# A change to a kernel

A Trainium2 kernel in Tile for eight cores. Each change is traced through the code before it is run; then its result is given, and at the end why.

## The inputs

From the reference program:

~~~python
kernel_name = 'mk_conv_preact_d2_conv_nchw256_r4_3fde74'
~~~

The reference program's inputs, by name, type and shape, before any split over the cores:

~~~text
x: bfloat16 [32, 64, 56, 56]
L0_conv_w1: bfloat16 [32, 32, 3, 3]
L0_conv_w2: bfloat16 [32, 32, 3, 3]
L0_conv_g1: bfloat16 [32]
L0_conv_b1: bfloat16 [32]
L0_conv_g2: bfloat16 [64]
L0_conv_b2: bfloat16 [64]
L0_conv_g3: bfloat16 [32]
L0_conv_b3: bfloat16 [32]
L1_conv_dw_w: bfloat16 [64, 1, 3, 3]
L1_conv_dw_b: bfloat16 [64]
L1_conv_om_w: bfloat16 [216, 64]
L1_conv_om_b: bfloat16 [216]
L1_conv_vp_w: bfloat16 [64, 64]
L1_conv_vp_b: bfloat16 [64]
L1_conv_op_w: bfloat16 [64, 64]
~~~

## The kernel

This version passes the check below. Parts that the changes do not touch are left out, as marked.

~~~python
import numpy as np
import ml_dtypes
import concourse.bass as bass
import concourse.tile as tile
from concourse import mybir
from concourse.kernels.custom_comms.mesh import tile_mesh_allgather_device
from concourse.libnrt import PhysicalAddress
from concourse.replica_groups import get_dma_mask_from_physical, logical_to_physical_core_id
BF = mybir.dt.bfloat16
F32 = mybir.dt.float32
A = mybir.AluOpType
AF = mybir.ActivationFunctionType
ET = mybir.EngineType
GROUPS = [list(range(8))]
NPIX = 3136
EPS = 1e-5
CHUNKS = [[(0, 1), (1, 2), (3, 2), (5, 2)], [(0, 2), (2, 2), (4, 1), (5, 1), (6, 1)]]
SEM = (0, 0, 1, 1, 2, 3, 4, 5, 6)
PAIRS = {1: 0, 3: 2}
PAD = 58
PW = 56 + 2 * PAD
ROWS = (0, 9, 17, 25, 33, 41, 49, 56)
IDX = (0, 3, 4, 5, 8)
def input_shard_spec():
    return {"x": (("core_a", "core_b", "hbm"), None, None, None)}
def _consts():
    p = np.arange(128)
# ... lines 28 to 42 left out
    for qq in range(2):
        sel = n[:, None] == (2 * qq + mt)[None, :]
        mats.append(sel & (ca[:, None] == mc[None, :]))
        mats.append(sel & (cb[:, None] == mc[None, :]))
        mats.append(sel & (2 * ia[:, None] == mc[None, :]))
        mats.append(sel & (2 * ib[:, None] + 1 == mc[None, :]))
        mats.append(sel & (o4[:, None] == mc[None, :]))
    cb16 = np.concatenate([x.astype(np.float64) for x in mats], 1)
    o = np.arange(32)
# ... lines 52 to 60 left out
    cs = np.concatenate([x.astype(np.float64) for x in (ra, rb, r20, r21, sa, sb, s4)], 1)
    return cf, cb16.astype(ml_dtypes.bfloat16), cs.astype(ml_dtypes.bfloat16)
def kernel(tc, ins, outs):
    nc = tc.nc
    V, S, T, G = nc.vector, nc.scalar, nc.tensor, nc.gpsimd
# ... lines 66 to 72 left out
    lands = [[nc.dram_tensor(f"land{q}{k}", [8, 128, 8 * R * 56], BF) for k, (_, R) in enumerate(CHUNKS[q])] for q in range(2)]
    vds = [nc.dram_tensor(f"vpad{q}", [2, 60, 60 * 64], BF) for q in range(2)]
    def tt(o, a, b, op):
        V.tensor_tensor(out=o, in0=a, in1=b, op=op)
    def stt(o, a, s_, b, op0, op1):
        V.scalar_tensor_tensor(out=o, in0=a, scalar=s_, in1=b, op0=op0, op1=op1)
    with tc.tile_pool(name="const", bufs=1) as cp:
        CF = cp.tile([128, 256], F32, name="CF")
        CB = cp.tile([128, cb_np.shape[1]], BF, name="CB")
        CS = cp.tile([32, cs_np.shape[1]], BF, name="CS")
        PAIR, MSUM = CF[:, 0:128], CF[:, 128:256]
        ID = CB[:, 0:128]
        MASK = CB[:, 128:192]
        I2 = CB[:, 192:256]
        def PM(q, i):
            o = 256 + (q * 5 + i) * 128
            return CB[:, o : o + 128]
        DG = cp.tile([128, 9, 64], BF, name="DG")
        PAR = cp.tile([128, 8], F32, name="PAR")
        WOM = cp.tile([65, 3, 9, 8], BF, name="WOM")
        WV = cp.tile([128, 2, 8, 8], BF, name="WV")
        VB = cp.tile([1, 8, 8, 8], BF, name="VB")
        ONES = cp.tile([1, 128], BF, name="ONES")
        OPT = cp.tile([128, 2, 64], BF, name="OPT")
        DWB = cp.tile([128, 1], F32, name="DWB")
        HALF = cp.tile([128, 2, 2], F32, name="HALF")
        Xg = [cp.tile([128, 58, 60], BF, name=f"Xg{q}") for q in range(2)]
        Xn = [cp.tile([128, NPIX], BF, name=f"Xn{q}") for q in range(2)]
        Oq = [cp.tile([65, 49, 128], BF, name=f"O{q}") for q in range(2)]
        Vq = [cp.tile([128, 11, 704], BF, name="V0"), None]
        sSs = [cp.tile([128, 8, 64], BF, name=f"sS{i}") for i in range(2)]
        VBB = cp.tile([128, 64], F32, name="VBB")
        vss = {}
        FL = cp.tile([128, 9], F32, name="FL")
        FLS = cp.tile([128, 1], F32, name="FLS")
        FLA = cp.tile([128, 8], F32, name="FLA")
        ONEF = cp.tile([128, 1], F32, name="ONEF")
        FLJ = cp.tile([1, 8], F32, name="FLJ")
        FLI = cp.tile([1, 1], mybir.dt.int32, name="FLI")
        with tc.tile_pool(name="ph1", bufs=1) as pp, tc.tile_pool(name="tmp", bufs=2) as tp:
            W1a = pp.tile([128, 9, 64], BF, name="W1a")
            W1b = pp.tile([128, 9, 64], BF, name="W1b")
            W2a = pp.tile([128, 9, 64], BF, name="W2a")
            W2b = pp.tile([128, 9, 64], BF, name="W2b")
            Xa = pp.tile([128, NPIX], BF, name="Xa")
            Xb = pp.tile([128, NPIX], BF, name="Xb")
            w1s = pp.tile([32, 288], BF, name="w1s")
            w2s = pp.tile([32, 288], BF, name="w2s")
# ... lines 121 to 124 left out
            nc.gpsimd.dma_start(out=CB[:, 0:256], in_=cb_d[:, 0:256])
            for i, (Xt, base) in enumerate(((Xa, 0), (Xb, 16))):
                for c0, c1 in ((0, 1344), (1344, 3136)):
                    for d in range(2):
                        b0 = base + 8 * (d if i == 0 else 1 - d)
                        (nc.sync, nc.scalar)[d].dma_start(out=Xt[64 * d : 64 * d + 64, c0:c1], in_=xv[:, b0 : b0 + 8, c0:c1])
            ld = nc.sync.dma_start
            ld(out=w2s[:], in_=ins["L0_conv_w2"][:, :, :, :].rearrange("o i a b -> o (i a b)"))
            par = pp.tile([32, 8], BF, name="par")
# ... lines 134 to 137 left out
            omw = pp.tile([108, 2, 64], BF, name="omw")
            ld(out=omw[:], in_=ins["L1_conv_om_w"][:, :].rearrange("(s p) c -> p s c", s=2))
            omb = pp.tile([65, 216], BF, name="omb")
            ld(out=omb[64:65, :], in_=ins["L1_conv_om_b"][:].unsqueeze(0))
            vpw = pp.tile([64, 64], BF, name="vpw")
            ld(out=vpw[:], in_=ins["L1_conv_vp_w"][:, :])
            vpb = pp.tile([1, 64], BF, name="vpb")
            ld(out=vpb[:], in_=ins["L1_conv_vp_b"][:].unsqueeze(0))
            opw = pp.tile([64, 64], BF, name="opw")
            ld(out=opw[:], in_=ins["L1_conv_op_w"][:, :])
            dww = pp.tile([128, 9], BF, name="dww")
            dwb = pp.tile([128, 1], BF, name="dwb")
# ... lines 150 to 154 left out
            Sa = pp.tile([128, 58, 58], BF, name="Sa")
            Sb = pp.tile([128, 58, 58], BF, name="Sb")
# ... lines 157 to 162 left out
            def rpow(o, i, e):
                w = i.shape[1]
                V.tensor_scalar(out=o, in0=i, scalar1=EPS, scalar2=None, op0=A.add)
                G.tensor_tensor(out=o, in0=o, in1=HALF[:, 0 if e < 0 else 1, 0:w], op=A.pow)
            L1 = pp.tile([32, 9, 2, 4, 2, 8], BF, name="L1")
            L2 = pp.tile([32, 2, 9, 4, 2, 8], BF, name="L2")
# ... lines 169 to 173 left out
            def build(wps, dst, halves):
                p1 = wps.tile([128, 8, 64], F32, tag="wp1", bufs=2, name="wp1")
                p2 = wps.tile([128, 64], F32, tag="wp2", bufs=1, name="wp2")
                for t in range(9):
                    for d in range(2):
                        lt, r = halves(d, t)
                        o_ = p1[64 * d : 64 * d + 64, t, :] if t < 8 else p2[64 * d : 64 * d + 64, :]
                        T.matmul(o_, lhsT=lt, rhs=CS[:, r * 64 : r * 64 + 64], start=True, stop=True)
                V.tensor_tensor(out=dst[:, 0:8, :], in0=p1[:], in1=MASK.unsqueeze(1).to_broadcast([128, 8, 64]), op=A.mult)
                V.tensor_tensor(out=dst[:, 8, :], in0=p2[:], in1=MASK, op=A.mult)
            def l1(t, h):
                return L1[:, t, h].rearrange("o n q j -> o (n q j)")
            def l2(ab, t):
                return L2[:, ab, t].rearrange("o n q j -> o (n q j)")
            with tc.tile_pool(name="wps", bufs=1, space=bass.MemoryType.PSUM) as wps:
                build(wps, W1a, lambda d, t: (l1(t, d), 0))
                build(wps, W1b, lambda d, t: (l1(t, 1 - d), 1))
            NM = pp.tile([128, 2, 2], F32, name="NM")
            GS = pp.tile([128, 4], F32, name="GS")
            MG = pp.tile([128, 2], F32, name="MG")
            VG = pp.tile([128, 2], F32, name="VG")
            RG = pp.tile([128, 2], F32, name="RG")
            RI = pp.tile([128, 2], F32, name="RI")
            NEGM = pp.tile([128, 2], F32, name="NEGM")
            BS = pp.tile([128, 4], F32, name="BS")
            with tc.tile_pool(name="gps", bufs=1, space=bass.MemoryType.PSUM) as gps:
                jb = tp.tile([128, 1344], BF, tag="jb", bufs=1, name="jb")
                for i, Xt in enumerate((Xa, Xb)):
                    S.activation(out=jb[:], in_=Xt[:, 1792:3136], func=AF.Identity, scale=1.0 / NPIX, accum_out=BS[:, i : i + 1])
                    S.activation(out=jb[:], in_=Xt[:, 1792:3136], func=AF.Square, scale=1.0 / 56.0, accum_out=BS[:, 2 + i : 3 + i])
                for i, Xt in enumerate((Xa, Xb)):
                    nb = 4
                    bs = tp.tile([128, 7, 6], F32, tag="bs", name="bs")
# ... lines 207 to 213 left out
                gp = gps.tile([128, 4], F32, name="gp")
# ... lines 215 to 224 left out
            def sgn(St, k, src, bias, scale=1.0):
                S.activation(out=St[:, 1 + ROWS[k] : 1 + ROWS[k + 1], 1:57], in_=src.rearrange("p (y w) -> p y w", w=56), func=AF.Sign, bias=bias, scale=scale)
            RS = [slice(56 * ROWS[k], 56 * ROWS[k + 1]) for k in range(7)]
            for k in range(7):
                for i, (Xt, St) in enumerate(((Xa, Sa), (Xb, Sb))):
                    sgn(St, k, Xt[:, RS[k]], NEGM[:, i : i + 1])
            X1 = pp.tile([128, NPIX], F32, name="X1")
            X1b = pp.tile([128, NPIX], BF, name="X1b")
            AC = pp.tile([128, 3, 7], F32, name="AC")
            ST = pp.tile([128, 8], F32, name="ST")
            ALL = pp.tile([128, 8, 8], F32, name="ALL")
            tmp = pp.tile([128, 8], F32, name="tmp8")
            DM = pp.tile([128, 2], F32, name="DM")
            opp = pp.tile([64, 8, 8], BF, name="opp")
            dwf = pp.tile([128, 9], F32, name="dwf")
            Z = pp.tile([64, 960], BF, name="Z")
# ... lines 241 to 260 left out
            for q in range(2):
                for t in range(2):
                    for r0 in (0, 58):
                        ld(out=vds[q][t, r0 : r0 + 2, :].rearrange("r (a b) -> (r a) b", b=960), in_=Z[0:8, :])
                    flat = vds[q][t].rearrange("r c -> (r c)")
                    side = flat[1 * 3840 + 58 * 64 : 1 * 3840 + 58 * 64 + 57 * 3840].rearrange("(r c) -> r c", c=3840)[:, 0:256]
                    ld(out=side, in_=Z[0:57, 0:256])
            def prep_stats():
                tt(DM[:], NM[:, :, 0], MG[:], A.subtract)
                tt(ST[:, 2:3], DM[:, 0:1], RG[:, 0:1], A.mult)
                tt(ST[:, 1:2], DM[:, 1:2], RG[:, 1:2], A.mult)
                tt(tmp[:, 0:2], DM[:], DM[:], A.mult)
                tt(tmp[:, 0:2], tmp[:, 0:2], NM[:, :, 1], A.add)
                tt(tmp[:, 0:2], tmp[:, 0:2], RG[:], A.mult)
                tt(ST[:, 5:6], tmp[:, 0:1], RG[:, 0:1], A.mult)
                tt(ST[:, 4:5], tmp[:, 1:2], RG[:, 1:2], A.mult)
                tt(RM[:], RG[:], MG[:], A.mult)
            def prep_w2(wps):
                build(wps, W2a, lambda d, t: (l2(0, t), 2 + d))
                build(wps, W2b, lambda d, t: (l2(1, t), 2 + (1 - d)))
                pq = wps.tile([128, 8], F32, tag="wp2", bufs=1, name="pq")
                for lo, hi, sc in ((0, 1, 256), (1, 2, 384), (2, 4, 256), (4, 5, 384), (6, 8, 512)):
                    T.matmul(pq[:, lo:hi], lhsT=CS[:, sc : sc + 128], rhs=par[:, lo:hi], start=True, stop=True)
                V.tensor_copy(out=PAR[:, 0:5], in_=pq[:, 0:5])
                V.tensor_copy(out=PAR[:, 6:8], in_=pq[:, 6:8])
            def prep_om(wps):
                po = wps.tile([64, 2, 108], BF, tag="wm", bufs=1, name="po")
                for s in range(2):
                    T.transpose(po[:, s, :], omw[:, s, :], ID[0:108, 0:108])
                for src, p0, p1_ in ((po[:].rearrange("p s c -> p (s c)"), 0, 64), (omb[64:65, :], 64, 65)):
                    sv = src.rearrange("p (g j) -> p j g", j=27)
                    V.tensor_copy(out=WOM[p0:p1_, 0], in_=sv[:, 0:18:2, :])
                    V.tensor_copy(out=WOM[p0:p1_, 1], in_=sv[:, 1:18:2, :])
                    V.tensor_copy(out=WOM[p0:p1_, 2], in_=sv[:, 18:27, :])
                for t in range(9):
                    V.tensor_scalar(out=DG[:, t, :], in0=I2, scalar1=dwf[:, t : t + 1], scalar2=None, op0=A.mult)
            def prep_proj(wps):
                pv = wps.tile([64, 64], BF, tag="wm", bufs=1, name="pv")
# ... lines 299 to 302 left out
                pb = wps.tile([128, 64], F32, tag="wm", bufs=1, name="pb")
                T.matmul(pb[:], lhsT=ONES[:], rhs=vbv, start=True, stop=True)
                V.tensor_copy(out=VBB[:], in_=pb[:])
                pop = wps.tile([64, 64], BF, tag="wm", bufs=1, name="pop")
# ... lines 307 to 309 left out
            RM = pp.tile([128, 2], F32, name="RM")
            with tc.tile_pool(name="cps", bufs=4, space=bass.MemoryType.PSUM) as cps, tc.tile_pool(name="wps1", bufs=1, space=bass.MemoryType.PSUM) as wps:
# ... lines 312 to 315 left out
                def square1(s):
                    sq = tp.tile([128, 448], F32, tag="sq", name="sq")
                    S.activation(out=sq[:], in_=X1[:, 448 * s : 448 * s + 448], func=AF.Square, accum_out=AC[:, 1, s : s + 1])
                for s in range(7):
                    ps = cps.tile([128, 448], F32, tag="cv", name="ps")
# ... lines 321 to 325 left out
                    lk = tp.tile([128, 448], F32, tag="lk", name="lk")
                    S.mul(out=lk[:], in_=ps[:], mul=0.01)
                    V.scalar_tensor_tensor(out=X1[:, sl], in0=ps[:], scalar=1.0, in1=lk[:], op0=A.mult, op1=A.max, accum_out=AC[:, 0, s : s + 1])
                    jk = tp.tile([128, 448], F32, tag="jk", name="jk")
# ... lines 330 to 339 left out
            with tc.tile_pool(name="eps", bufs=1, space=bass.MemoryType.PSUM) as eps:
# ... lines 341 to 345 left out
                TT = pp.tile([128, 8], F32, name="TT")
                SA = pp.tile([128, 8], F32, name="SA")
                V.tensor_reduce(out=SA[:], in_=ALL[:].rearrange("p r f -> p f r"), op=A.add, axis=mybir.AxisListType.X)
                ep = eps.tile([128, 8], F32, name="ep")
                T.matmul(ep[:], lhsT=MSUM, rhs=SA[:], start=True, stop=True)
                V.tensor_copy(out=TT[:], in_=ep[:])
            c = lambda t_, i: t_[:, i : i + 1]
            D = pp.tile([128, 20], F32, name="D")
            KA, KX, GA, KB, GB, RAT, a1, s2b, cov, s2a, u0, u1, v1 = (c(D, i) for i in range(13))
            VE, SQ = D[:, 13:16], D[:, 16:19]
            g1, g2b, g2a, b2a, b2b, _, g3, b3 = (c(PAR, i) for i in range(8))
            def gpow(o, i):
                G.tensor_tensor(out=o, in0=i, in1=HALF[:, 0, 0 : i.shape[1]], op=A.pow)
# ... lines 359 to 374 left out
            U0 = tp.tile([128, 504], F32, tag="U", bufs=4, name="U")
# ... lines 376 to 384 left out
            def u3(k):
                if k > 0:
                    n = 56 * (ROWS[k + 1] - ROWS[k])
                    Us[k] = tp.tile([128, 504], F32, tag="U", bufs=4, name="U")
                    stt(Us[k][:, 0:n], X1[:, RS[k]], RAT, Xa[:, RS[k]], A.mult, A.add)
            def bin3(k):
                n = 56 * (ROWS[k + 1] - ROWS[k])
                sgn(Sb, k, Xb[:, RS[k]], GB, KB)
                sgn(Sa, k, Us[k][:, 0:n], GA, KX)
# ... lines 394 to 397 left out
            X4 = pp.tile([128, NPIX], BF, name="X4")
            AC4 = pp.tile([128, 2, 7], F32, name="AC4")
            ST4 = pp.tile([128, 2], F32, name="ST4")
            ALL4 = pp.tile([128, 8, 2], F32, name="ALL4")
            WR = [[pp.tile([128, 128], BF, name=f"WR{q}{i}") for i in range(4)] for q in range(2)]
            BH = pp.tile([128, 3, 2], BF, name="BH")
            def hilo(i, src):
                V.tensor_copy(out=BH[:, i, 0:1], in_=src)
                tt(BH[:, i, 1:2], src, BH[:, i, 0:1], A.subtract)
            def square4(s):
                sl = slice(448 * s, 448 * s + 448)
                sq = tp.tile([128, 448], F32, tag="sq", name="sq")
                if s % 2 == 0:
                    S.activation(out=sq[:], in_=X4[:, sl], func=AF.Square, accum_out=AC4[:, 1, s : s + 1])
                else:
                    V.scalar_tensor_tensor(out=sq[:], in0=X4[:, sl], scalar=1.0, in1=X4[:, sl], op0=A.mult, op1=A.mult, accum_out=AC4[:, 1, s : s + 1])
            def evac4(s, pss):
                sl = slice(448 * s, 448 * s + 448)
                lk = tp.tile([128, 448], F32, tag="lk", name="lk")
                S.copy(out=lk[:], in_=pss[1][:])
                tt(lk[:], pss[0][:], lk[:], A.add)
                V.scalar_tensor_tensor(out=X4[:, sl], in0=lk[:], scalar=0.01, in1=lk[:], op0=A.mult, op1=A.max, accum_out=AC4[:, 0, s : s + 1])
# ... lines 420 to 424 left out
            with tc.tile_pool(name="cps2", bufs=3, space=bass.MemoryType.PSUM) as cps:
                pss_s = []
                for s in range(7):
                    pss = [cps.tile([128, 448], F32, tag=f"cv{ab}", name=f"ps2{ab}") for ab in range(2)]
                    pss_s.append(pss)
                    for t in range(9):
                        dy, dx = t // 3, t % 3
                        for ab, (Wt, St) in enumerate(((W2a, Sa), (W2b, Sb))):
                            for g in range(2):
                                d = g if ab == 0 else 1 - g
                                T.matmul(pss[ab][64 * g : 64 * g + 64, :], lhsT=Wt[64 * d : 64 * d + 64, t, :], rhs=St[64 * d : 64 * d + 64, 8 * s + dy : 8 * s + dy + 8, dx : dx + 56], start=t == 0, stop=t == 8)
                    if s + 2 < 7:
# ... lines 437 to 455 left out
            A3 = pp.tile([128, 4], F32, name="A3")
            KQ = pp.tile([128, 2], F32, name="KQ")
            NM2 = cp.tile([128, 2, 2], F32, name="NM2")
            dps_cm = tc.tile_pool(name="dps", bufs=1, space=bass.MemoryType.PSUM)
            dps = dps_cm.__enter__()
            BANKS = {"acc": 4, "om": 2, "po": 1, "pt": 1}
            def bank(tag, shape, dt=F32):
                return dps.tile(shape, dt, tag=tag, bufs=BANKS[tag], name="b" + tag)
            psx = [[None] * 7, [None] * 7]
            def xmm(q, s, i):
                sl = slice(448 * s, 448 * s + 448)
                T.matmul(psx[q][s][:], lhsT=WR[q][i][:], rhs=(Xa, Xb, X1b, X4)[i][:, sl], start=i == 0, stop=i == 3)
            def xpre(s):
                psx[0][s] = bank(("acc", "acc", "acc", "acc", "om", "om", "po")[s], [128, 448])
                for i in range(3):
                    xmm(0, s, i)
            SA4 = pp.tile([128, 2], F32, name="SA4")
# ... lines 473 to 477 left out
            T4 = pp.tile([128, 2], F32, name="T4")
# ... lines 479 to 502 left out
            bss = [cp.tile([128, 7, 6], F32, name=f"bs{q}") for q in range(2)]
            def xevac(q, s):
                S.activation(out=Xn[q][:, 448 * s : 448 * s + 448], in_=psx[q][s][:], func=AF.Identity, bias=KQ[:, q : q + 1])
            def xstat(q, s):
                V.bn_stats(out=bss[q][:, s, :], in_=Xn[q][:, 448 * s : 448 * s + 448])
            GSQ = [cp.tile([128, 6], F32, name=f"gs{q}") for q in range(2)]
            def gn2a(q):
                gs = GSQ[q]
                V.bn_aggr(out=NM2[:, q, :], in_=bss[q][:].rearrange("p a b -> p (a b)"))
                V.tensor_copy(out=gs[:, 0:1], in_=NM2[:, q, 0:1])
                stt(gs[:, 1:2], gs[:, 0:1], gs[:, 0:1], NM2[:, q, 1:2], A.mult, A.add)
            def gn2b(q):
                gs = GSQ[q]
                gp = bank("pt", [128, 2])
                T.matmul(gp[:], lhsT=PAIR, rhs=gs[:, 0:2], start=True, stop=True)
                V.tensor_copy(out=gs[:, 2:4], in_=gp[:])
                tt(gs[:, 4:5], gs[:, 2:3], gs[:, 2:3], A.mult)
                stt(gs[:, 4:5], gs[:, 3:4], EPS, gs[:, 4:5], A.add, A.subtract)
                gpow(gs[:, 4:5], gs[:, 4:5])
            def gn2c(q):
                gs = GSQ[q]
                stt(gs[:, 5:6], gs[:, 2:3], -1.0, gs[:, 4:5], A.mult, A.mult)
                V.tensor_scalar(out=Xg[q][:, 1:57, 2:58], in0=Xn[q][:].rearrange("p (y w) -> p y w", w=56), scalar1=gs[:, 4:5], scalar2=gs[:, 5:6], op0=A.mult, op1=A.add)
            def value_mm(q, j4, eng, tag="om"):
                if j4 == 0:
                    vss[q] = cp.tile([112, 2, 30, 64], BF, tag="vs", name="vs")
                vs = vss[q]
                xin = Xg[q][:, 1:57, :].rearrange("p y (hf j) -> p (y hf) j", hf=2)
                nj = min(4, 30 - 4 * j4)
                ps = bank(tag, [128, 4, 2, 64])
                if eng is S:
                    T.matmul(ps[0:112, 0:nj], lhsT=ONES[:, 0:112], rhs=VB[:, 0 : 2 * nj].rearrange("p a c g -> p (a c g)"), start=True, stop=False)
                for j in range(nj):
                    T.matmul(ps[0:112, j], lhsT=xin[:, :, 4 * j4 + j], rhs=WV[:].rearrange("p t c g -> p (t c g)"), start=eng is V, stop=eng is V or j == nj - 1)
                o_ = vs[:, :, 4 * j4 : 4 * j4 + nj, :].rearrange("p t j c -> p j t c")
                if eng is S:
                    S.copy(out=o_, in_=ps[0:112, 0:nj])
                else:
                    tt(o_, ps[0:112, 0:nj], VBB[0:112, :].unsqueeze(1).unsqueeze(1).to_broadcast([112, nj, 2, 64]), A.add)
            def value_dma(q):
                vs, Vt = vss[q], Vq[q]
                for t in range(2):
                    for hf in range(2):
                        c0 = 2 - 2 * hf
                        nc.sync.dma_start(
                            out=vds[q][t, 2:58, 128 + hf * 28 * 64 : 128 + (hf + 1) * 28 * 64],
                            in_=vs[hf:112:2, t, c0 : c0 + 28].rearrange("p j c -> p (j c)"),
                        )
                for t in range(2):
                    for rb in range(8):
                        src = bass.AP(tensor=vds[q][t].tensor, offset=vds[q][t, 7 * rb, :].offset, ap=[[448, 8], [3840, 11], [1, 704]])
                        nc.sync.dma_start(out=Vt[64 * t + 8 * rb : 64 * t + 8 * rb + 8, :, :], in_=src)
            def dw_group(q, rp, engs, tag="om"):
                pss = [bank(tag, [128, 392]) for _ in range(2)]
                for tap in range(9):
                    dy, dx = tap // 3, tap % 3
                    for i in range(2):
                        rb = 2 * rp + i
                        for t in range(2):
                            T.matmul(pss[t][64 * i : 64 * i + 64, :], lhsT=DG[64 * t : 64 * t + 64, tap, :], rhs=Xg[q][64 * t : 64 * t + 64, 7 * rb + dy : 7 * rb + dy + 7, 1 + dx : 57 + dx], start=tap == 0, stop=tap == 8)
                for i in range(2):
                    rb = 2 * rp + i
                    for t in range(2):
                        o_ = Oq[q][0:64, :, 64 * t + 8 * rb : 64 * t + 8 * rb + 8].rearrange("p (y w) b -> p y b w", w=7)
                        i_ = pss[t][64 * i : 64 * i + 64, :].rearrange("p (y b w) -> p y b w", y=7, b=8)
                        if engs[t] is S:
                            S.activation(out=o_, in_=i_, func=AF.Identity, bias=DWB[64 * i : 64 * i + 64, :])
                        else:
                            engs[t].tensor_scalar(out=o_, in0=i_, scalar1=DWB[64 * i : 64 * i + 64, :], scalar2=None, op0=A.add)
            if True:
                for s in range(7):
                    xevac(0, s)
                    xstat(0, s)
                def xq1(s):
                    psx[1][s] = bank(("acc", "acc", "acc", "acc", "po", "acc", "acc")[s], [128, 448])
                    for i in range(4):
                        xmm(1, s, i)
                    xevac(1, s)
                gn2a(0)
                xq1(0)
                xq1(1)
                gn2b(0)
                xq1(2)
                xq1(3)
                gn2c(0)
                for i in range(4):
                    value_mm(0, 2 * i, V)
                    value_mm(0, 2 * i + 1, V)
                    if i < 3:
                        xq1(4 + i)
                    dw_group(0, i, (S, V), "acc")
                    for s in ((0, 1), (2, 3, 4), (5, 6), ())[i]:
                        xstat(1, s)
                value_dma(0)
                gn2a(1)
                gn2b(1)
            order_cm.__exit__(None, None, None)
        with tc.tile_pool(name="dcn", bufs=1) as dp, tc.tile_pool(name="dt", bufs=2) as dt_:
            Vq[1] = dp.tile([128, 11, 704], BF, name="V1")
            jobs = [(q, k, y0, R) for q in range(2) for k, (y0, R) in enumerate(CHUNKS[q])]
            NJ = len(jobs)
            OMs, Hs, Ps, ACC, OTs = {}, {}, {}, {}, {}
            def om_pair(ji, l, eng):
                q, kc, y0, R = jobs[ji]
                nl = 7 * R
                if l == 0:
                    OMs[ji] = dt_.tile([128, 27, nl, 8], BF, tag="OM", name="OM")
                OM = OMs[ji]
                w = min(2, nl - l)
                ps = bank("om", [128, 2, 216])
                for i in range(w):
                    T.matmul(ps[:, i, :], lhsT=Oq[q][:, 7 * y0 + l + i, :], rhs=WOM[:].rearrange("p a k g -> p (a k g)"), start=True, stop=True)
                o_, i_ = OM[:, :, l : l + w, :].rearrange("p k l g -> p l k g"), ps[:, 0:w, :].rearrange("p l (k g) -> p l k g", g=8)
                if eng is S:
                    S.copy(out=o_, in_=i_)
                else:
                    V.tensor_copy(out=o_, in_=i_)
            def hat_pieces(ji, eng=None):
                q, kc, y0, R = jobs[ji]
                f = 56 * R
                def view():
                    if ji not in Hs:
                        Hs[ji] = dt_.tile([128, 3, 2, 9 * f], BF, tag="H", bufs=2, name="H")
                    return Hs[ji][:].rearrange("p r t k -> p r (t k)"), OMs[ji][:, 0:18].rearrange("p k l g -> p (k l g)")
                def h1():
                    hv, omf = view()
                    S.activation(out=hv[:, 1], in_=omf, func=AF.Abs)
                def h4():
                    hv, omf = view()
                    S.activation(out=hv[:, 1], in_=hv[:, 1], func=AF.Identity, scale=-1.0, bias=ONEF[:])
                def h0():
                    hv, omf = view()
                    if eng is None:
                        S.activation(out=hv[:, 0], in_=omf, func=AF.Relu, scale=-1.0)
                    else:
                        eng.tensor_scalar(out=hv[:, 0], in0=omf, scalar1=-1.0, scalar2=0.0, op0=A.mult, op1=A.max)
                def h2():
                    hv, omf = view()
                    if eng is None:
                        S.activation(out=hv[:, 2], in_=omf, func=AF.Relu)
                    else:
                        eng.tensor_scalar(out=hv[:, 2], in0=omf, scalar1=0.0, scalar2=None, op0=A.max)
                return (h1, h0, h2) if eng is not None else (h1, h0, h2, h4)
            def far(ji):
                f = 56 * jobs[ji][3]
                jk = dt_.tile([128, 18 * f], BF, tag="jk", bufs=1, name="jk")
                S.activation(out=jk[:], in_=Hs[ji][:, 1].rearrange("p t k -> p (t k)"), func=AF.Relu, scale=-1.0, accum_out=FL[:, ji : ji + 1])
            def hats(ji, eng=None):
                for fn in hat_pieces(ji, eng):
                    fn()
            def coefs(ji):
                q, kc, y0, R = jobs[ji]
                f = 56 * R
                us = R / 2.0
                OM, H = OMs[ji], Hs[ji]
                mk = OM[:, 18:27].rearrange("p k l g -> p (k l g)")
                hv = H[:].rearrange("p r t k -> p r (t k)")
                P = dt_.tile([128, 3, 3, 3, 3 * f], BF, tag="P", name="P")
                HM = dt_.tile([128, 3, 9 * f], BF, tag="HM", bufs=1, name="HM")
                Pf = P[:].rearrange("p r dy s k -> p (r dy) (s k)")
                Pg = Pf.rearrange("p a (i f) -> p a i f", f=f)
                Ps[ji] = Pg
                def pk(r):
                    tt(
                        P[:, r].rearrange("p dy s k -> p s dy k"),
                        HM[:, r, :].rearrange("p (dy k) -> p dy k", dy=3).unsqueeze(1).to_broadcast([128, 3, 3, 3 * f]),
                        H[:, :, 1, :].rearrange("p s (dy k) -> p s dy k", dy=3),
                        A.mult,
                    )
                def by(d0, d1, s0, s1, i0, i1, st):
                    tt(Pg[:, d0:d1, i0:i1:st, :], Pg[:, d0:d1, i0:i1:st, :], Pg[:, s0:s1, i0:i1:st, :], A.add)
                L = [] if ji >= 3 else [(0.6, lambda: V.tensor_scalar(out=hv[:, 1], in0=hv[:, 1], scalar1=-1.0, scalar2=1.0, op0=A.mult, op1=A.add))]
                L.append((1.6, lambda: tt(HM[:], H[:, :, 0, :], mk.unsqueeze(1).to_broadcast([128, 3, 9 * f]), A.mult)))
                L += [(1.6, lambda r=r: pk(r)) for r in range(3)]
                L.append((1.1, lambda: tt(Pf[:, :, 3 * f : 5 * f], Pf[:, :, 3 * f : 5 * f], Pf[:, :, f : 3 * f], A.add)))
                L.append((1.1, lambda: tt(Pf[:, :, 4 * f : 6 * f], Pf[:, :, 4 * f : 6 * f], Pf[:, :, 6 * f : 8 * f], A.add)))
                for a_ in ((3, 5, 1, 3), (4, 6, 6, 8)):
                    for b_, w in (((0, 9, 4), 0.4), ((3, 6, 2), 0.3)):
                        L.append((w, lambda a_=a_, b_=b_: by(*a_, *b_)))
                return [(d * us, fn) for d, fn in L]
            def epilogue(ji, cc):
                q, kc, y0, R = jobs[ji]
                accs = ACC[ji]
                xnv = Xn[q][:].rearrange("p (b y w) -> p b y w", y=7, w=56)
                sTs = {}
                def e1(r):
                    if r == 0:
                        OTs[ji] = dt_.tile([128, 8, R, 56], BF, tag="OT", name="OT")
                    S.copy(out=sSs[r][:, 0:7, :].rearrange("p a b -> p (a b)"), in_=accs[r][:])
                def e2(r):
                    pt = bank("pt", [128, 4, 128], BF)
                    for i in range(4):
                        T.transpose(pt[:, i, :], sSs[r][:, 2 * i : 2 * i + 2, :].rearrange("p a b -> p (a b)"), ID)
                    sTs[r] = dt_.tile([128, 4, 128], BF, tag="sT", name="sT")
                    S.copy(out=sTs[r][:], in_=pt[:])
                def e3(r):
                    po = bank("po", [128, 7, 64])
                    T.matmul(po[:], lhsT=ID, rhs=xnv[:, :, y0 + r, :].rearrange("p b (c w) -> p w b c", w=7), start=True, stop=False)
                    for t in range(2):
                        for l2_ in range(2):
                            ns = 4 - l2_
                            T.matmul(po[64 * t : 64 * t + 64, l2_:7:2, :], lhsT=OPT[:, l2_, :], rhs=sTs[r][:, 0:ns, 64 * t : 64 * t + 64], start=False, stop=(l2_ == 1))
                    S.copy(out=OTs[ji][:, :, r, :].rearrange("p b (c w) -> p w b c", w=7), in_=po[:].rearrange("p w (b c) -> p w b c", b=8))
                first = {a: b for b, a in PAIRS.items()}
                def send():
                    OT = OTs[ji]
                    land = lands[q][kc]
                    otf = OT[:].rearrange("p b r w -> p (b r w)")
                    ov = out[:, :, :, :].rearrange("(k q t) c (b y) w -> q k (t c) b y w", q=2, t=2, b=8)[q]
                    sem = cc.sems[SEM[ji]]
                    for arm in tc.SwitchCoreId([ET.Pool, ET.SP], n=128):
                        rank = arm.logical % 8
                        base = arm.logical - rank
                        phys = [logical_to_physical_core_id(base + r_, arm.node_id_4) for r_ in range(8)]
                        if rank == 0:
                            cc.wait_entry_barrier(synchronizes=[land[:]])
                            tot = sum(bin(get_dma_mask_from_physical(phys[r_], phys[0])).count("1") for r_ in range(1, 8))
                            if ji in first:
                                cc.wait_inc(sem, 2 * tot, acquire=[land[:], lands[0][first[ji]][:]])
                            elif ji not in PAIRS:
                                cc.wait_inc(sem, tot, acquire=[land[:]])
                            nc.sync.dma_start(out=ov[0][:, :, y0 : y0 + R, :], in_=OT[:])
                            nc.sync.dma_start(out=ov[1:8][:, :, :, y0 : y0 + R, :].rearrange("k c b y w -> k c b (y w)"), in_=land[1:8].rearrange("k c (b m) -> k c b m", b=8))
                        else:
                            pa = PhysicalAddress.from_phys(phys[0], node_id=arm.node_id_4)
                            cc.remote_dma(land[rank], otf, remote_sem=sem, pid=pa.pnc, routing_id=pa.rid, dma_engine_mask=get_dma_mask_from_physical(phys[rank], phys[0]))
                st = [lambda r=r: e1(r) for r in range(R)] + [lambda r=r: e2(r) for r in range(R)] + [lambda r=r: e3(r) for r in range(R)]
                return st, send
            def period(ji, cl, side):
                q, kc, y0, R = jobs[ji]
                Pg = Ps[ji]
                Vr = Vq[q][:].rearrange("p r (w c g) -> p r w c g", c=8, g=8)
                ACC[ji] = accs = [bank("acc", [128, 448]) for _ in range(R)]
                C = sum(d for d, _ in cl)
                dv, dg = 0.1 + 0.24 * R, 0.1 + 0.87 * R
                npool = 8 if ji == 0 else int((C + 25 * dv) / (dv + dg))
                nd = 25 - npool
                state = {"n": 0}
                def prod(eng, ip):
                    d = state["n"]
                    state["n"] += 1
                    Dy, Dx = d // 5, d % 5
                    pr = dt_.tile([128, R, 7, 8, 8], BF, tag=f"pr{ip}", bufs=(5, 3)[ip], name="pr")
                    cfv = Pg[:, IDX[Dy], IDX[Dx], :].rearrange("p (r w g) -> p r w g", r=R, w=7).unsqueeze(3).to_broadcast([128, R, 7, 8, 8])
                    eng.tensor_tensor(out=pr[:], in0=Vr[:, y0 + Dy : y0 + Dy + R, Dx : Dx + 7], in1=cfv, op=A.mult)
                    for r in range(R):
                        T.matmul(accs[r][:], lhsT=ID, rhs=pr[:, r].rearrange("p w c g -> p (w c g)"), start=d == 0, stop=d == 24)
                ev = []
                t, ct, ci = 0.0, 0.0, 0
                for i in range(nd):
                    t += dv
                    ev.append((t, lambda: prod(V, 0)))
                    while ci < len(cl) and (i == nd - 1 or ct + 0.5 * cl[ci][0] <= 1.1 * C * (i + 1) / nd):
                        t += cl[ci][0]
                        ct += cl[ci][0]
                        ev.append((t, cl[ci][1]))
                        ci += 1
                ev += [(dg * (j + 1), lambda: prod(G, 1)) for j in range(npool)]
                ev += side
                for _, fn in sorted(ev, key=lambda e: e[0]):
                    fn()
            def flag():
                ps = bank("om", [128, 8])
                T.matmul(ps[0:1, :], lhsT=ONEF[:], rhs=FLA[:], start=True, stop=True)
                S.activation(out=FLJ[:], in_=ps[0:1, :], func=AF.Identity, accum_out=FLS[0:1, :])
                S.activation(out=FLI[:], in_=FLS[0:1, :], func=AF.Sign)
            with tc.collective(replica_groups=GROUPS, shared_outs=[l_[:] for ls in lands for l_ in ls] + [FLA[:]], sems=8, alternate_barrier_sems=True) as cc:
              with tc.manual_schedule(engines={ET.PE, ET.DVE, ET.Activation, ET.Pool, ET.SP}):
                for l in range(0, 7 * jobs[0][3], 2):
                    om_pair(0, l, (S, V)[(l // 2) % 2])
                hats(0, V)
                cl = coefs(0)
                for l in range(0, 7 * jobs[1][3], 2):
                    om_pair(1, l, S)
                for _, fn in cl[:2]:
                    fn()
                gn2c(1)
                for _, fn in cl[2:5]:
                    fn()
                hats(1, V)
                for _, fn in cl[5:]:
                    fn()
                dw_group(1, 0, (S, S), "acc")
                dw_group(1, 1, (S, S), "om")
                for ji in range(NJ):
                    R = jobs[ji][3]
                    side = []
                    if ji > 0:
                        st, send = epilogue(ji - 1, cc)
                        dt = 1.4 if R == 2 else 0.7
                        for i, fn in enumerate(st):
                            side.append((0.3 + dt * i, fn))
                        if ji - 1 in PAIRS.values():
                            held = send
                        else:
                            if ji - 1 in PAIRS:
                                side.append((0.3 + dt * (len(st) + 0.4), held))
                            side.append((0.3 + dt * (len(st) + 0.5), send))
                    if ji + 2 < NJ:
                        t0, dt = (0.5, 0.9) if ji == 0 else (1.0, 1.4)
                        for i, l in enumerate(range(0, 7 * jobs[ji + 2][3], 2)):
                            side.append((t0 + dt * i, lambda l=l, ji=ji: om_pair(ji + 2, l, S)))
                        hp = hat_pieces(ji + 2, V if ji == 0 else None)
                        if ji == 0:
                            side.append((8.9, lambda: far(0)))
                        elif ji == 1:
                            side.append((10.9, lambda: far(1)))
                        for i, fn in enumerate(hp):
                            side.append(((9.0, 9.1, 9.2)[i] if ji == 0 else 11.0 + 1.7 * i, fn))
                    if ji > 0 and ji + 1 < NJ:
                        side.append((3.0, lambda ji=ji: far(ji + 1)))
                    if ji == 0:
                        for i in range(4):
                            side.append((9.5 + 1.2 * i, lambda i=i: value_mm(1, i, S)))
                    if ji == 1:
                        for i in range(4):
                            side.append((0.4 + 1.4 * i, lambda i=i: value_mm(1, 4 + i, S)))
                        side.append((7.0, lambda: value_dma(1)))
                        side.append((8.0, lambda: dw_group(1, 2, (S, S))))
                        side.append((12.0, lambda: dw_group(1, 3, (S, S))))
                    if ji == NJ - 2:
                        side.append((5.0, lambda: V.tensor_reduce(out=FLS[:], in_=FL[:], op=A.add, axis=mybir.AxisListType.X)))
                        side.append((5.01, lambda: cc.remote_dma_broadcast_einops(FLA[:], FLS[:], remote_sem=cc.sems[7], repeat="R p f -> S p (R f)")))
                    if ji == NJ - 1:
                        side.append((5.0, lambda: cc.wait_inc(cc.sems[7], 16, acquire=[FLA[:]])))
                        side.append((5.5, flag))
                    period(ji, coefs(ji + 1) if ji + 1 < NJ else [], side)
                st, send = epilogue(NJ - 1, cc)
                for fn in st:
                    fn()
                send()
        def slow():
            vbig = nc.dram_tensor("vbig", [2, PW, PW * 64], BF)
            red = nc.dram_tensor("red", [1, 256], F32)
            kdr = nc.dram_tensor("kdr", [1, 1], F32)
            mine = nc.dram_tensor("mine", [2, 128, NPIX], BF)
            every = nc.dram_tensor("every", [8, 2, 128, NPIX], BF)
            NK = 9 * 392
            with tc.tile_pool(name="slow", bufs=1) as sp:
                OMF = sp.tile([128, 27, 49, 8], F32, name="OMF")
                HY = sp.tile([128, NK], F32, name="HY")
                HX = sp.tile([128, NK], F32, name="HX")
                CO = sp.tile([128, 392], F32, name="CO")
                VD = sp.tile([128, 7, 448], BF, name="VD")
                SA_ = sp.tile([128, NPIX], F32, name="SACC")
                DYT = sp.tile([128, 1], F32, name="DYT")
                DXT = sp.tile([128, 1], F32, name="DXT")
                MX = sp.tile([128, 2], F32, name="MX")
                MR = sp.tile([1, 256], F32, name="MR")
                KI = sp.tile([1, 1], mybir.dt.int32, name="KI")
                KF = sp.tile([1, 2], F32, name="KF")
                KB_ = sp.tile([128, 1], F32, name="KB_")
                sT = sp.tile([128, 4, 128], BF, name="sTs")
                py = OMF[:, 0:9].rearrange("p k l g -> p (k l g)")
                px = OMF[:, 9:18].rearrange("p k l g -> p (k l g)")
                mk = OMF[:, 18:27].rearrange("p k l g -> p (k l g)")
                pyx = OMF[:, 0:18].rearrange("p k l g -> p (k l g)")
                Zb = HY[:].bitcast(BF)
                for q in range(2):
                    V.memset(HY[:], 0.0)
                    flat = vbig[:, :, :].rearrange("t r c -> (t r c)").rearrange("(i p c) -> i p c", p=128, i=8)
                    for i in range(8):
                        nc.sync.dma_start(out=flat[i], in_=Zb[:, 0 : 2 * PW * PW // 16])
                    nc.sync.dma_start(out=vbig[:, PAD : PAD + 56, PAD * 64 : (PAD + 56) * 64], in_=vds[q][:, 2:58, 128 : 128 + 3584])
                    for l in range(49):
                        ps = bank("om", [128, 216])
                        T.matmul(ps[:], lhsT=Oq[q][:, l, :], rhs=WOM[:].rearrange("p a k g -> p (a k g)"), start=True, stop=True)
                        V.tensor_copy(out=OMF[:, :, l, :], in_=ps[:].rearrange("p (k g) -> p k g", g=8))
                    for k in range(9):
                        for i, d in ((k, k // 3 - 1), (9 + k, k % 3 - 1)):
                            if d:
                                V.tensor_scalar(out=OMF[:, i], in0=OMF[:, i], scalar1=float(d), scalar2=None, op0=A.add)
                    V.tensor_reduce(out=MX[:, 0:1], in_=pyx, op=A.max, axis=mybir.AxisListType.X)
                    V.tensor_reduce(out=MX[:, 1:2], in_=pyx, op=A.min, axis=mybir.AxisListType.X)
                    V.tensor_scalar(out=MX[:, 1:2], in0=MX[:, 1:2], scalar1=-1.0, scalar2=None, op0=A.mult)
                    nc.sync.dma_start(out=red[:, :].rearrange("o (p f) -> (o p) f", f=2), in_=MX[:])
                    nc.sync.dma_start(out=MR[:], in_=red[:, :])
                    V.tensor_reduce(out=KF[:, 0:1], in_=MR[:], op=A.max, axis=mybir.AxisListType.X)
                    V.tensor_scalar(out=KI[:], in0=KF[:, 0:1], scalar1=56.0, scalar2=1.5, op0=A.min, op1=A.add)
                    V.tensor_scalar(out=KF[:, 1:2], in0=KI[:], scalar1=-1.0, scalar2=None, op0=A.mult)
                    nc.sync.dma_start(out=kdr[:, :], in_=KF[:, 1:2])
                    nc.sync.dma_start(out=KB_[:], in_=kdr[0:1, :].to_broadcast([128, 1]))
                    kv = nc.values_load(KI[:], min_val=1, max_val=PAD)
                    V.memset(SA_[:], 0.0)
                    V.tensor_copy(out=DYT[:], in_=KB_[:])
                    with tc.For_i(PAD - kv, PAD + 1 + kv, 1) as iy:
                        V.tensor_scalar(out=HY[:], in0=py, scalar1=DYT[:], scalar2=None, op0=A.subtract)
                        S.activation(out=HY[:], in_=HY[:], func=AF.Abs)
                        V.tensor_scalar(out=HY[:], in0=HY[:], scalar1=-1.0, scalar2=1.0, op0=A.mult, op1=A.add)
                        stt(HY[:], HY[:], 0.0, mk, A.max, A.mult)
                        V.tensor_copy(out=DXT[:], in_=KB_[:])
                        with tc.For_i(PAD - kv, PAD + 1 + kv, 1) as ix:
# ... lines 895 to 912 left out
                    OTF = VD[:].rearrange("p r c -> p (r c)").rearrange("p (b r w) -> p b r w", b=8, r=7)
# ... lines 914 to 936 left out
~~~

## The check

Each version is built for the chip and then run in the instruction-level simulator with its race detector on. The run must end, and the outputs must be finite and agree with the reference within bounds. A version can fail by a data race, a semaphore race, a deadlock, NaN or inf, wrong values, a read of memory that it has not written, or a refusal by the build. The simulator fills memory that was never written with NaN and refuses most reads of bytes that still belong to an earlier tile. Tile gives a tile its slot at its first write; tiles of one tag take their slots in the order in which the code first writes them, while other ready work may be reordered; a deadlock over slots is found when the kernel is built. The race detector takes semaphore waits and drains, with what follows from them, as order. Queue order serves between TensorE's matmuls and transposes, except in the row-tile case below; on another engine it does not order a compute instruction's write after an earlier compute instruction's read, whatever the distance. It also counts as data races, when nothing orders them, two engines on one PSUM bank and 32-partition quadrant, reads included; two matmuls from different row tiles of one tiling mode into one bank and quadrant; and two Pool instructions in which different Q7 cores both read or both write the same 16 partitions, the cores being counted from each operand's start partition. A wait on an engine's compute instruction covers its earlier compute instructions. Most reads of SBUF or PSUM bytes last written under another tensor's name are refused, padding included.

## Change 1, to the kernel above

~~~diff
--- before.py
+++ after.py
@@ -642,7 +642,7 @@
                         S.activation(out=hv[:, 2], in_=omf, func=AF.Relu)
                     else:
                         eng.tensor_scalar(out=hv[:, 2], in0=omf, scalar1=0.0, scalar2=None, op0=A.max)
-                return (h1, h0, h2) if eng is not None else (h1, h0, h2, h4)
+                return (h1, h0, h2) if ji < 4 else (h1, h0, h2, h4)
             def far(ji):
                 f = 56 * jobs[ji][3]
                 jk = dt_.tile([128, 18 * f], BF, tag="jk", bufs=1, name="jk")
@@ -671,7 +671,7 @@
                     )
                 def by(d0, d1, s0, s1, i0, i1, st):
                     tt(Pg[:, d0:d1, i0:i1:st, :], Pg[:, d0:d1, i0:i1:st, :], Pg[:, s0:s1, i0:i1:st, :], A.add)
-                L = [] if ji >= 3 else [(0.6, lambda: V.tensor_scalar(out=hv[:, 1], in0=hv[:, 1], scalar1=-1.0, scalar2=1.0, op0=A.mult, op1=A.add))]
+                L = [] if ji >= 4 else [(0.6, lambda: V.tensor_scalar(out=hv[:, 1], in0=hv[:, 1], scalar1=-1.0, scalar2=1.0, op0=A.mult, op1=A.add))]
                 L.append((1.6, lambda: tt(HM[:], H[:, :, 0, :], mk.unsqueeze(1).to_broadcast([128, 3, 9 * f]), A.mult)))
                 L += [(1.6, lambda r=r: pk(r)) for r in range(3)]
                 L.append((1.1, lambda: tt(Pf[:, :, 3 * f : 5 * f], Pf[:, :, 3 * f : 5 * f], Pf[:, :, f : 3 * f], A.add)))
@@ -735,7 +735,7 @@
                 ACC[ji] = accs = [bank("acc", [128, 448]) for _ in range(R)]
                 C = sum(d for d, _ in cl)
                 dv, dg = 0.1 + 0.24 * R, 0.1 + 0.87 * R
-                npool = 8 if ji == 0 else int((C + 25 * dv) / (dv + dg))
+                npool = 13 if ji == 0 else int((C + 25 * dv) / (dv + dg))
                 nd = 25 - npool
                 state = {"n": 0}
                 def prod(eng, ip):
@@ -799,27 +799,30 @@
                                 side.append((0.3 + dt * (len(st) + 0.4), held))
                             side.append((0.3 + dt * (len(st) + 0.5), send))
                     if ji + 2 < NJ:
-                        t0, dt = (0.5, 0.9) if ji == 0 else (1.0, 1.4)
-                        for i, l in enumerate(range(0, 7 * jobs[ji + 2][3], 2)):
-                            side.append((t0 + dt * i, lambda l=l, ji=ji: om_pair(ji + 2, l, S)))
+                        R2 = jobs[ji + 2][3]
+                        t0, dt = (0.4, 0.9) if ji == 0 else (0.4, 1.1)
+                        npair = (7 * R2 + 1) // 2
+                        for i in range(npair):
+                            side.append((t0 + dt * i, lambda l=2 * i, ji=ji: om_pair(ji + 2, l, S)))
+                        th = t0 + dt * npair
                         hp = hat_pieces(ji + 2, V if ji == 0 else None)
-                        if ji == 0:
-                            side.append((8.9, lambda: far(0)))
-                        elif ji == 1:
-                            side.append((10.9, lambda: far(1)))
+                        if ji < 2:
+                            side.append((th - 0.01, lambda ji=ji: far(ji)))
                         for i, fn in enumerate(hp):
-                            side.append(((9.0, 9.1, 9.2)[i] if ji == 0 else 11.0 + 1.7 * i, fn))
+                            side.append((th + (0.1 if ji == 0 else 0.9 * R2) * i, fn))
                     if ji > 0 and ji + 1 < NJ:
-                        side.append((3.0, lambda ji=ji: far(ji + 1)))
+                        side.append((15.0 if R == 2 else 7.0, lambda ji=ji: far(ji + 1)))
                     if ji == 0:
+                        side.append((10.0, lambda: dw_group(1, 2, (S, S))))
+                    if ji == 1:
+                        side.append((5.5, lambda: dw_group(1, 3, (S, S))))
+                    if ji == 2:
                         for i in range(4):
-                            side.append((9.5 + 1.2 * i, lambda i=i: value_mm(1, i, S)))
-                    if ji == 1:
+                            side.append((9.0 + 2.2 * i, lambda i=i: value_mm(1, i, S)))
+                    if ji == 3:
                         for i in range(4):
-                            side.append((0.4 + 1.4 * i, lambda i=i: value_mm(1, 4 + i, S)))
+                            side.append((1.0 + 1.5 * i, lambda i=i: value_mm(1, 4 + i, S)))
                         side.append((7.0, lambda: value_dma(1)))
-                        side.append((8.0, lambda: dw_group(1, 2, (S, S))))
-                        side.append((12.0, lambda: dw_group(1, 3, (S, S))))
                     if ji == NJ - 2:
                         side.append((5.0, lambda: V.tensor_reduce(out=FLS[:], in_=FL[:], op=A.add, axis=mybir.AxisListType.X)))
                         side.append((5.01, lambda: cc.remote_dma_broadcast_einops(FLA[:], FLS[:], remote_sem=cc.sems[7], repeat="R p f -> S p (R f)")))
~~~

### Trace

1. The hunks in order.
 - `hat_pieces` omits `h4` for `ji < 4` instead of whenever `eng` is given. This touches H row 1.
 - `coefs` puts the VectorE `1 - |x|` piece in for `ji` up to 3, formerly 2. It writes H row 1.
 - `npool` for job 0 goes from 8 to 13. This touches tags `pr0` (5 slots), `pr1` (3 slots) and an `acc` bank.
 - In the side list, om pairs start at 0.4 and hats at `th`. `far(0)` and `far(1)` move to `th - 0.01`, and `far(ji + 1)` goes from 3.0 to 15.0 or 7.0. This touches tags OM, H and jk, the `om` banks and FL.
 - `dw_group(1, 2)` moves to period 0 and `dw_group(1, 3)` to 5.5 of period 1. `value_mm(1, ...)` moves to periods 2 and 3, and `value_dma(1)` to period 3. This touches Oq[1], the `vs` tile, vds[1] and Vq[1].

2. Jobs by hand. CHUNKS gives R = 1, 2, 2, 2 for jobs 0 to 3 (q = 0) and R = 2, 2, 1, 1, 1 for jobs 4 to 8 (q = 1), so NJ = 9. Period ji multiplies for job ji, runs `coefs(ji + 1)` and prepares om and hats for ji + 2.

3. Does each H row 1 become `1 - |x|` exactly once? Jobs 0, 1 and 2 pass V, run h1, h0, h2, and get the VectorE piece in coefs. Job 3 is prepared in period 1 with `eng` None. It now returns three pieces, and `[] if ji >= 4` gives it the VectorE piece. Jobs 4 to 8 run h4 and get no piece. The two thresholds agree: one conversion each, before `pk(r)` reads `H[:, :, 1, :]`.

4. Period 0 with `npool = 13`: `nd = 12`. C for coefs(1) is 0.6 + 1.6 + 4.8 + 2.2 + 1.4 = 10.6, and the `i == nd - 1` clause empties `cl` on the last trip. 12 + 13 = 25 calls, so d runs 0 to 24, with `start=d == 0` first and `stop=d == 24` last in emission order, whichever engine made the product. Each `pr` is consumed by its matmul in the same call, so a slot's release always precedes its next user in code order. In period 2, int(25.1 / 2.42) = 10, as with the former C of 10.0. The count holds.

5. Are om pairs complete before hats? For R2 = 2, npair = (14 + 1) // 2 = 7, l = 0, 2, ..., 12; for R2 = 1, npair = 4, l = 0, 2, 4, 6, with `w = min(2, nl - l)` = 1 at the last. The lambda binds `l=2 * i`. Period 0: pairs at 0.4 to 5.8, far(0) at 6.69, hats(2) at 6.7, 6.8, 6.9. Period 1: pairs to 7.0, far(1) at 8.09, hats(3) at 8.1, 9.9, 11.7. Period 2: h4 of job 4 at 8.1 + 5.4 = 13.5. All three end inside their own period.

6. Slots of OM and H, two each. OMs[2] takes job 0's slot at 0.4 of period 0; job 0's hats and its HM product with `mk` were written before period 0. Hs[2] at 6.7 follows far(0) at 6.69, the last reader of Hs[0]; Hs[3] at 8.1 follows far(1) at 8.09. For a later one, far(3) runs at 15.0 of period 2, while Hs[5], its successor, is first written in period 3. No first write precedes the last reader in code order, so no slot cycle forms.

7. Does om for job 4 see all of Oq[1]? It reads `Oq[q][:, 7 * y0 + l + i, :]`, all 128 columns, from 0.4 of period 2. Groups 0 and 1 are emitted before the loop, group 2 at 10.0 of period 0 and group 3 at 5.5 of period 1. Every block of columns has its writer first. The groups use the two `om` banks and evacuate on ScalarE in the same call, just as om_pair does, so bank reuse is a tracked release.

8. Value path for q = 1. `value_mm(1, 0..3)` run at 9.0, 11.2, 13.4, 15.6 of period 2, where j4 = 0 allocates `vs`. Then 4..7 run at 1.0, 2.5, 4.0, 5.5 of period 3 and `value_dma(1)` at 7.0. For j4 = 7, nj = min(4, 2) = 2, so columns to 30 are filled. Period 4 is the first reader of Vq[1], after the DMA that writes it. DMA order through vds[1] must come from completion semaphores; the Trainium skill's DMA page says the queue itself gives none. Tile generates those for the same tensor.

9. Could value_dma on SP now hang behind a send's wait? Rank 0 emits sends for jobs 0 and 1 in period 2, ahead of value_dma in SP order. Their increments come from the other ranks' `remote_dma`, which need those ranks' own work on jobs 0 and 1 and not rank 0's later DMAs. That delays rank 0 without closing a cycle.

10. `far(ji + 1)`, trip by trip. ji = 1: far(2) at 15.0, after coefs(2)'s conversion. ji = 2: far(3) at 15.0, after the conversion early in that period. ji = 6: R = 1, far(7) at 7.0. ji = 7: `ji > 0 and ji + 1 < NJ` holds and R = 1, so far(8) is at 7.0. It writes `accum_out=FL[:, ji : ji + 1]`, that is FL[:, 8].

11. Who reads FL? At `ji == NJ - 2`, which is 7, `side.append((5.0, lambda: V.tensor_reduce(out=FLS[:], in_=FL[:], ...` reads all nine columns. `sorted(ev, key=...)` puts 5.0 before 7.0, so the reduce is emitted before far(8). Formerly far(8) stood at 3.0. Tile follows code order: far(8)'s write becomes a write after the read and is never its producer.

12. Is FL[:, 8] written by anything else? The printed writers are `far` calls only: columns 0 to 7 are filled in periods 0 to 6. FL is a `bufs=1` tile in the outer const pool, and far(8) is emitted only once, so no earlier round supplies the byte. A memset of FL could sit in omitted setup lines; that is not shown. With no memset, each partition's sum takes in a never-written word, NaN in the simulator. FLS then carries it into the broadcast, FLA and `flag`. With a memset, the sum would merely miss job 8.

13. Weighing. Hat thresholds, slots, Oq[1] and the value path all close. The moved far(8) leaves the nine-column reduce reading one column before its only printed writer, on every schedule and every core. The cause is a read of unwritten memory, with NaN as its symptom. The forecast is a failure at that reduce, unless an unseen line clears FL.

Verdict before the run: it reads memory that it has not written, or goes out of bounds (chance of passing: 17 in 100).

### Result

The version read memory that it had not written, or went out of bounds.

~~~text
concourse.bass_interp.WorkerFailure: Worker process crashed during simulation: 2 (exit code 1), 3 (exit code 1), 4 (exit code 1), 6 (exit code 1), 7 (exit code 1), 8 (exit code 1)
Worker 2 raised RuntimeError: Attempt to read data for sbuf tensor FL_119 (id: 28) accessed memory that's partially uninitialized
(The other workers' errors are in this exception's `raised`, and on stderr.)
~~~

## Trying a fix

Steps 10 to 12 found it: the partially uninitialized FL_119 that worker 2 reports is `FL`, whose column 8 the reduce at 5.0 reads before far(8) at 7.0. The reduce and its broadcast must follow far(8); moving them keeps the changed far timing.

~~~diff
--- before.py
+++ after.py
@@ -825,6 +825,6 @@
                         side.append((7.0, lambda: value_dma(1)))
                     if ji == NJ - 2:
-                        side.append((5.0, lambda: V.tensor_reduce(out=FLS[:], in_=FL[:], op=A.add, axis=mybir.AxisListType.X)))
-                        side.append((5.01, lambda: cc.remote_dma_broadcast_einops(FLA[:], FLS[:], remote_sem=cc.sems[7], repeat="R p f -> S p (R f)")))
+                        side.append((7.5, lambda: V.tensor_reduce(out=FLS[:], in_=FL[:], op=A.add, axis=mybir.AxisListType.X)))
+                        side.append((7.51, lambda: cc.remote_dma_broadcast_einops(FLA[:], FLS[:], remote_sem=cc.sems[7], repeat="R p f -> S p (R f)")))
                     if ji == NJ - 1:
                         side.append((5.0, lambda: cc.wait_inc(cc.sems[7], 16, acquire=[FLA[:]])))
~~~

Period 7 now emits far(8) at 7.0, the reduce at 7.5 and the broadcast at 7.51, so all nine columns of `FL` are written first. The broadcast stays in period 7, after the send of job 6 and before the `wait_inc` of period 8, and the count of 16 is unchanged. No tile or slot is added. The remaining risk is a second fault in the moved value path or slot order that the crash hid; steps 3 to 9 read as sound. Chance of passing: 88 in 100.

The patched version passed the check.

The pass confirms that `far(8)` must precede the reduce, and that no other failure showed in the check; the patched version was not run on a chip. The patch cures the fault: column 8 is written first and job 8's sum enters FLS. The timing of `far` from the change stays. The reduce and the broadcast are emitted later in period 7. Both moved lines ran together, so neither is proven alone.

## Why change 1 failed

The deciding rule comes from the check and the message: a VectorE reduce may not read bytes never written. Tile takes code order as the dependency, so a writer emitted after the reduce cannot serve as its producer. In the starting kernel, 3.0 before 5.0 in period 7 protected the reduce.

A chip would be harmed by the code's own order (not run): stale SBUF bytes would enter FLS, FLA and `FLI`, and job 8's sum would be missed. What reads `FLI` is left out.

The trace in hindsight. The forecast before the run was right. Steps 10 and 11 decided it, comparing 7.0 with 5.0 in period 7.

Step 13's "with NaN as its symptom" is false: the simulator refused the read itself with a RuntimeError, before any NaN was reported. Step 12's "FLS then carries it into the broadcast, FLA and `flag`" is false of the run for the same reason: the read was refused, so no sum was formed to carry on. Step 7's "The groups use the two `om` banks" is false for group 0, which is called with "acc"; groups 1, 2 and 3 use `om`.

Step 12 left open a memset of FL in omitted lines. The result settles that none covered the bytes read. Recounting C = 10.6, the npool value 10, the hat times 8.1, 9.9 and 11.7, and the value times gives the same figures. The patched version's pass supports the closing of the hat, slot and value steps, since it moves only the reduce and the broadcast.

To carry over. When side work is re-timed by sort key, check for the last trips that every writer of an accumulator column still sorts before the one reduce that reads all columns, since Tile takes code order as the dependency.
